# A change to a kernel

A Trainium2 kernel in Tile. Each change is traced through the code before it is run; then its result is given, and at the end why.

## The inputs

From the reference program:

~~~python
kernel_name = 'mk_conv_attn_hybrid_d2_conv_nchw256_c1d509'
~~~

The reference program's inputs, by name, type and shape:

~~~text
x: float32 [8, 256, 32, 32]
L0_conv_wq: float32 [4, 64, 64]
L0_conv_wk: float32 [4, 64, 64]
L0_conv_wv: float32 [4, 64, 64]
L0_conv_w_off_dw: float32 [64, 1, 6, 6]
L0_conv_b_off_dw: float32 [64]
L0_conv_w_off_pw: float32 [2, 64]
L0_conv_cpb_w1: float32 [64, 2]
L0_conv_cpb_b1: float32 [64]
L0_conv_cpb_w2: float32 [64, 64]
L0_conv_cpb_b2: float32 [64]
L0_conv_cpb_w3: float32 [1, 64]
L0_conv_cpb_b3: float32 [1]
L0_conv_w_out: float32 [256, 256]
L0_conv_b_out: float32 [256]
L1_attn_q_weight: float32 [256, 256]
L1_ffn_router_w: float32 [8, 256]
L1_ffn_w1: float32 [8, 256, 256]
L1_ffn_b1: float32 [8, 256]
L1_ffn_w2: float32 [8, 256, 256]
L1_ffn_b2: float32 [8, 256]
~~~

## The kernel

This version passes the check below. Parts that the changes do not touch are left out, as marked.

~~~python
from contextlib import ExitStack
import numpy as np
import concourse.bass as bass
import concourse.tile as tile
from concourse import mybir
from concourse._compat import with_exitstack
F32 = mybir.dt.float32
I32 = mybir.dt.int32
AF = mybir.ActivationFunctionType
ALU = mybir.AluOpType
AX = mybir.AxisListType
PSUM = bass.MemoryType.PSUM
P = 128
C = 256
H = W = 32
N = H * W
NJ = 64
KS = 6
E = 8
Q = 256
EPS = 1e-5
LARGE, SMALL = 256, 128
def tiles_of(slots):
    return (2 * N + E * (slots - 1)) // slots
TILES = tiles_of(SMALL) + 1
ROWS = max(tiles_of(LARGE) * LARGE, TILES * SMALL)
_PAR = [
# ... lines 28 to 31 left out
_CST = [
    ("ident", 128), ("gavg", 128), ("base", 128), ("basef", 128),
    ("gq", 1), ("cx", 1), ("cy", 8), ("rev", 8),
    ("one", 1), ("before", 128), ("full", 8), ("upto", E * E), ("tiles", TILES), ("form", 12),
]
def _columns(spec):
    at, out = 0, {}
    for name, n in spec:
        out[name] = slice(at, at + n)
        at += n
    return out, at
PAR, NPAR = _columns(_PAR)
CST, NCST = _columns(_CST)
STEPS = 128
TURNS = STEPS // 2
def second_form(b, table, n):
    return n % 2 == 1
def in_order(tc, free):
    last, loose = {}, {}
    def after(ins, before):
        tc.add_manual_dep(
            ins, before.name,
            mybir.DependencyInfo(mybir.DependencyClass.NoSync, mybir.DependencyReason.DATA),
            reason="in order",
        )
    for ins in tc.nc.cur_bb.bb.instructions:
        before, others = last.get(ins.engine), loose.setdefault(ins.engine, [])
        if before is not None and (ins.name in free or not others):
            after(ins, before)
        if ins.name in free:
            others.append(ins)
        else:
            for other in others:
                after(ins, other)
            others.clear()
            last[ins.engine] = ins
@with_exitstack
def tile_conv_attn_hybrid(ctx: ExitStack, tc: tile.TileContext, x, par, qw, w1, w2_, cst, out):
    nc = tc.nc
    NB = x.shape[0]
    cpool = ctx.enter_context(tc.tile_pool(name="const", bufs=1))
    one = ctx.enter_context(tc.tile_pool(name="one", bufs=1))
    small = ctx.enter_context(tc.tile_pool(name="small", bufs=2))
    t8 = ctx.enter_context(tc.tile_pool(name="t8", bufs=7))
    t2 = ctx.enter_context(tc.tile_pool(name="t2", bufs=11))
    hpool = ctx.enter_context(tc.tile_pool(name="h", bufs=1))
    w1pool = ctx.enter_context(tc.tile_pool(name="w1", bufs=2))
    w2pool = ctx.enter_context(tc.tile_pool(name="w2", bufs=2))
    abpool = ctx.enter_context(tc.tile_pool(name="ab", bufs=2))
    dram = ctx.enter_context(tc.tile_pool(name="dram", bufs=3, space=bass.MemoryType.DRAM))
    ps_s = ctx.enter_context(tc.tile_pool(name="ps_s", bufs=1, space=PSUM))
    ps_h = ctx.enter_context(tc.tile_pool(name="ps_h", bufs=2, space=PSUM))
    ps_a = ctx.enter_context(tc.tile_pool(name="ps_a", bufs=1, space=PSUM))
    ps_m = ctx.enter_context(tc.tile_pool(name="ps_m", bufs=2, space=PSUM))
    def big(name):
        return t8.tile([P, 2, N], F32, tag="t8", name=name)
    def low(name, shape=(P, 2, Q)):
        return t2.tile(list(shape), F32, tag="t2", name=name)
    def psum(name):
        return ps_m.tile([P, 512], F32, tag="ps", name=name)
    def tokens(name):
        return big(name).rearrange("p a (m d) -> p (a m) d", d=C)
    def acc(name):
        return ps_a.tile([P, 512], F32, tag="acc", name=name)
    attending = sorting = False
    def aside(name):
        return psum(name) if attending else acc(name)
    def xin(b):
        return x[b].rearrange("(k p) h w -> p k (h w)", p=P)
    xb0 = big("xb")
    nc.sync.dma_start(out=xb0, in_=xin(0))
    cs = cpool.tile([P, NCST], F32, name="cs")
    nc.scalar.dma_start(out=cs, in_=cst)
    pr_ = cpool.tile([P, NPAR], F32, name="pr_")
    nc.scalar.dma_start(out=pr_, in_=par)
    qwt = cpool.tile([P, 2, C], F32, name="qwt")
    nc.sync.dma_start(out=qwt, in_=qw.rearrange("(k p) e -> p k e", p=P))
    def par_(name):
        return pr_[:, PAR[name]]
    def cst_(name):
        return cs[:, CST[name]]
# ... lines 113 to 121 left out
    pwf = cpool.tile([P, 4, 32], F32, name="pwf")
    nc.vector.tensor_copy(pwf, pw.unsqueeze(2).to_broadcast([P, 4, 32]))
    frames = [cpool.tile([P, 36, 2, W + 2], F32, name=f"qp{n}") for n in range(2)]
    for qp in frames:
        nc.gpsimd.memset(qp, 0.0)
    c3s = [cpool.tile([P, 2, 2, 16], F32, name=f"c3{n}") for n in range(2)]
    for c3 in c3s:
        nc.gpsimd.memset(c3, 0.0)
    kvd = cpool.tile([P, 2, P], F32, name="kvd")
    nc.gpsimd.memset(kvd, 0.0)
    ncb2 = cpool.tile([P, 1], F32, name="ncb2")
    nc.vector.tensor_scalar(ncb2, par_("cb2"), -1.0, None, ALU.mult)
    lin_ = cpool.tile([P, 2], F32, name="lin_")
    lp = psum("lin")
# ... lines 136 to 138 left out
    lp = psum("lin")
# ... lines 140 to 142 left out
    lin = cpool.tile([P, 2, 12], F32, name="lin")
    nc.vector.tensor_scalar(lin[:, 0], cst_("form"), lp[:, 0:1], None, ALU.mult)
    nc.vector.tensor_scalar(lin[:, 1], cst_("form"), lp[:, 1:2], par_("cb3"), ALU.mult, ALU.add)
    def inside(qp, k, h):
        return qp.rearrange("p (f r) k x -> p r f k x", f=4)[:, 4 * h : 4 * h + 4, :, k, 1 : W + 1]
    def halves(h):
        return slice(h * 512, (h + 1) * 512)
    def quarter(q):
        return slice(q * Q, (q + 1) * Q)
    def run(steps):
        for _ in steps:
            pass
    xss = [nc.dram_tensor(f"xs{n}", [ROWS, C], F32, kind="Internal").ap() for n in range(2)]
    power = cpool.tile([P, 8], F32, name="power")
# ... lines 157 to 160 left out
    run0, run1, run2 = (cpool.tile([P, 14, E], F32, name=f"run{n}") for n in range(3))
# ... lines 162 to 164 left out
    ends = cpool.tile([P, 9], F32, name="ends")
    nc.vector.memset(ends, 0.0)
    def prep(b, xb, st):
        qp = frames[b % 2]
        stats = small.tile([P, 2, 2, 6], F32, name="stats")
        mv = small.tile([P, 2, 2], F32, name="mv")
        for k in range(2):
            for h in range(2):
                nc.vector.bn_stats(stats[:, k, h, :], xb[:, k, halves(h)])
            nc.vector.bn_aggr(mv[:, k, :], stats[:, k, :, :].rearrange("p h s -> p (h s)"))
            yield
        gm = aside("gm")
        nc.tensor.matmul(gm[:, 0:2], lhsT=cst_("gavg"), rhs=mv[:, :, 0], start=True, stop=True)
        gmean = small.tile([P, 2], F32, name="gmean")
        nc.vector.tensor_copy(gmean, gm[:, 0:2])
        dm = small.tile([P, 2], F32, name="dm")
        nc.vector.tensor_sub(dm, mv[:, :, 0], gmean)
        nc.vector.tensor_mul(dm, dm, dm)
        nc.vector.tensor_add(dm, dm, mv[:, :, 1])
        yield
        gv = aside("gv")
        nc.tensor.matmul(gv[:, 0:2], lhsT=cst_("gavg"), rhs=dm, start=True, stop=True)
        grs = small.tile([P, 2], F32, name="grs")
        nc.vector.tensor_scalar(grs, gv[:, 0:2], EPS, None, ALU.add)
        yield
        nc.gpsimd.tensor_tensor(grs, grs, power[:, 0:2], ALU.pow)
        yield
        xn = xb
        for k in range(2):
            nc.vector.tensor_scalar(
                xn[:, k, :], xb[:, k, :], gmean[:, k : k + 1], grs[:, k : k + 1], ALU.subtract, ALU.mult
            )
            yield
        for k in range(2):
            for h in range(2):
                qs = (aside if h else psum)("qs")
                nc.tensor.matmul(qs, lhsT=wq[:, k, :], rhs=xn[:, k, halves(h)], start=True, stop=True)
                nc.scalar.copy(inside(qp, k, h), qs.rearrange("p (r f x) -> p r f x", f=4, x=W))
            yield
        oc = one.tile([P, 16, 8], F32, name="oc")
        dw = par_("dw")
        for t in range(KS * KS):
            ky, kx = divmod(t, KS)
            row = (26, 0, 9, 18, 27, 1)[ky]
            tap = qp[:, row : row + 8].rearrange("p r k x -> p (r k) x")[:, :, kx : kx + 29 : 4]
            if t == 0:
                nc.vector.tensor_scalar(oc, tap, dw[:, 0:1], par_("dwb"), ALU.mult, ALU.add)
            else:
                nc.vector.scalar_tensor_tensor(oc, tap, dw[:, t : t + 1], oc, ALU.mult, ALU.add)
            if t % 3 == 2:
                yield
        nc.scalar.activation(oc, oc, AF.Gelu)
        oa = oc.rearrange("p (y k) x -> p k y x", k=2)
        yield
        op = aside("op")
        for g in range(2):
            for c in range(2):
                nc.tensor.matmul(
                    op.rearrange("p (c k g y x) -> p c k g y x", c=2, k=2, g=2, x=8)[:, c, :, g, :, :],
                    lhsT=pw[:, 2 * g + c : 2 * g + c + 1].to_broadcast([P, P]), rhs=oa, start=True, stop=True,
                )
        opf = psum("opf")
        nc.tensor.matmul(
            opf[:, 0:128].rearrange("p (k y x) -> p k y x", k=2, x=8),
            lhsT=pwf.rearrange("p a x -> p (a x)"), rhs=oa, start=True, stop=True,
        )
        gk = one.tile([P, 640], F32, name="gk")
# ... lines 232 to 234 left out
        for c in range(2):
            gc = gk[:, c * 256 : (c + 1) * 256].rearrange("p (n j) -> p n j", j=NJ)
            nc.vector.scalar_tensor_tensor(
                gc, gc, 4.0, base[:, c * NJ : (c + 1) * NJ].unsqueeze(1).to_broadcast([P, 4, NJ]), ALU.mult, ALU.add
            )
        nc.vector.scalar_tensor_tensor(gk[:, 512:640], gk[:, 512:640], 4.0, cst_("basef"), ALU.mult, ALU.add)
        nc.vector.tensor_scalar(gk, gk, 2.0 / 7.0, -1.0, ALU.mult, ALU.add)
        ft = one.tile([P, 2 * NJ], F32, name="ft")
        nc.vector.tensor_scalar(ft, gk[:, 512:640], -1.0, cst_("gq"), ALU.mult, ALU.add)
        yield
        fl = gk[:, 512:640]
        nc.scalar.activation(fl, ft, AF.Abs)
        nc.scalar.activation(fl, fl, AF.Ln, bias=1.0)
        yield
        nc.vector.tensor_scalar(ft, ft, 0.0, 2.0, ALU.is_ge, ALU.mult)
        nc.vector.scalar_tensor_tensor(ft, ft, -1.0, fl, ALU.add, ALU.mult)
        yield
        fp = aside("fp")
        nc.tensor.transpose(fp[:, 0:128], ft, ident)
        fr = ft.rearrange("p (c f) -> p c f", c=2)
        fpv = fp[:, 0:128].rearrange("p (g c x) -> p c g x", g=2, c=2)
        nc.vector.tensor_copy(fr[:, 0].rearrange("p (g x) -> p g x", g=2), fpv[:, 0])
        nc.vector.tensor_copy(
            fr[:, 1].rearrange("p (h g y) -> p h g y", h=2, g=2),
            fpv[:, 1].rearrange("p g (h y) -> p h g y", h=2),
        )
        fd = dram.tile([2, NJ, P], F32, name="fd")
# ... lines 262 to 270 left out
        yield
        nc.vector.tensor_scalar(gk[:, 0:512], gk[:, 0:512], 1.0, 16.0, ALU.add, ALU.mult)
        yield
        hx = gk[:, 0:256]
        nc.scalar.activation(hx, gk[:, 0:256], AF.Abs, bias=cst_("cx"))
        nc.scalar.activation(hx, hx, AF.Relu, bias=1.0, scale=-1.0)
        wt = big("wt")
        wt = wt.rearrange("p a (t f) -> p (a t) f", f=256)
# ... lines 279 to 281 left out
        yield
        for t in range(0, 10, 2):
            if t:
                w2_ = wt[:, t - 2 : t, :]
                nc.gpsimd.tensor_tensor(w2_, w2_, hx.unsqueeze(1).to_broadcast([P, 2, 256]), ALU.mult)
            if t < 8:
                tp = aside("tp")
                tpv = tp.rearrange("p (t k c) -> p t k c", k=2, c=P)
                for u in range(2):
                    for k in range(2):
                        nc.tensor.transpose(tpv[:, u, k, :], xn[:, k, (t + u) * P : (t + u + 1) * P], ident)
                nc.scalar.copy(xt[:, t : t + 2], tpv)
                for u in (t, t + 1):
                    nc.scalar.activation(wt[:, u, :], gk[:, 256:512], AF.Abs, bias=cy[:, u : u + 1])
                w2_ = wt[:, t : t + 2, :]
                nc.scalar.activation(w2_, w2_, AF.Relu, bias=1.0, scale=-1.0)
            yield
        st["sampled"] = True
        kv = aside("kv")
        for k in range(2):
            for t in range(8):
                nc.tensor.matmul(
                    kv[:, k * P : (k + 1) * P], lhsT=xt[:, t, k, :], rhs=wt[:, t, k * P : (k + 1) * P],
                    start=(t == 0), stop=(t == 7),
                )
        if b == 0:
            yield
        for g in range(2):
            d = slice(g * 64, (g + 1) * 64)
            nc.vector.tensor_copy(
                kvd[d].rearrange("p k (q g m) -> p k q g m", q=4, g=2)[:, :, :, g, :],
                kv[d, 0:256].rearrange("p (k j) -> p k j", k=2)[:, :, d].rearrange("p k (m q) -> p k q m", q=4),
            )
        yield
        kp = aside("kp")
        for k in range(2):
            nc.tensor.matmul(kp[:, k * P : (k + 1) * P], lhsT=wk[:, k, :], rhs=kvd[:, k, :], start=True, stop=True)
        for k in range(2):
            nc.tensor.matmul(
                kp[:, (2 + k) * P : (3 + k) * P], lhsT=kvd[:, k, :], rhs=wv[:, k, :], start=True, stop=True
            )
        kd = small.tile([P, 2, P], F32, name="kd")
        nc.vector.tensor_scalar(kd, kp[:, 0:256].rearrange("p (k j) -> p k j", k=2), 0.125, None, ALU.mult)
        vt = small.tile([P, 2, P], F32, name="vt")
        nc.vector.tensor_copy(vt, kp[:, 256:512].rearrange("p (k j) -> p k j", k=2))
        for kh in range(4):
            ch = c3[:, kh // 2, kh % 2]
            f = 4 * min(b, 2) + kh
            nc.vector.tensor_scalar(ch, ch, lin[:, 0, f : f + 1], lin[:, 1, f : f + 1], ALU.mult, ALU.add)
        st.update(kd=kd, vt=vt, qp=qp, c3=c3)
        yield
    def terms(b, k, h, part):
        number = 4 * k + 2 * h + part
        fd = sts[b]["fd"].rearrange("k (s r) f -> k r s f", r=2)
        ta = abpool.tile([P, 16, 2, 32], F32, name="ta")
        nb = abpool.tile([P, 16, 2, 16], F32, name="nb")
        nc_ = abpool.tile([P, 2, 8, 16], F32, name="nc")
        taf = ta.rearrange("p s g x -> p s (g x)")
        nbf = nb.rearrange("p s g y -> p s (g y)")
        ss = slice(part * 16, (part + 1) * 16)
        for r in range(2):
            rs = slice(64 * r, 64 * r + 64)
            nc.sync.dma_start(out=taf[rs], in_=fd[k, r, ss, 0:64].partition_broadcast(64))
            nc.sync.dma_start(out=nbf[rs], in_=fd[k, r, ss, 64 + 32 * h : 96 + 32 * h].partition_broadcast(64))
        def scale():
            nc.scalar.activation(taf, taf, AF.Identity, bias=par_("cb1"), scale=par_("w1x"))
            nc.vector.tensor_scalar(nbf, nbf, par_("w1y"), -1.0, ALU.mult, ALU.mult)
        def second():
            cps = [psum("cp") for _ in range(2)]
            for r, g in ((0, 0), (1, 1), (0, 1), (1, 0)):
                rs, gs = slice(64 * r, 64 * r + 64), slice(64 * g, 64 * g + 64)
                nc.tensor.matmul(
                    cps[r][gs, 0:128], lhsT=par_("w2")[rs, gs], rhs=nb[rs, 1::2, g, :],
                    start=True, stop=True, tile_position=(64 * r, 64 * g),
                )
            for r in range(2):
                nc.scalar.activation(
                    nc_[:, r].rearrange("p s y -> p (s y)"), cps[r][:, 0:128], AF.Identity, bias=ncb2,
                )
        return (ta, nb, nc_, b, number), scale, second
    def first_layer(terms_, n):
        ta, nb, nc_, of, number = terms_
        h1 = hpool.tile([P, 2, 16, W], F32, name="h1", bufs=6)
        a = ta[:, n].unsqueeze(2).to_broadcast([P, 2, 16, W])
        b = nb[:, n].unsqueeze(3).to_broadcast([P, 2, 16, W])
        if second_form(of, number, n):
            nc.vector.tensor_tensor(h1, a, b, ALU.max)
            return h1, nc_[:, :, n // 2]
        nc.gpsimd.tensor_tensor(h1, a, b, ALU.subtract)
        return h1, None
    def rectify(h1, nc_):
        if nc_ is None:
            nc.scalar.activation(h1, h1, AF.Relu)
    def second_layer(h1, nc_):
        h2p = ps_h.tile([P, 2, 512], F32, tag="h2p", name="h2p")
        for r, g in ((0, 0), (1, 1), (0, 1), (1, 0)):
            rs, gs = slice(64 * r, 64 * r + 64), slice(64 * g, 64 * g + 64)
            nc.tensor.matmul(
                h2p[gs, r, :], lhsT=par_("w2")[rs, gs], rhs=h1[rs, g].rearrange("p y x -> p (y x)"),
                start=True, stop=True, tile_position=(64 * r, 64 * g),
            )
        h2 = hpool.tile([P, 2, 512], F32, name="h2", bufs=6)
# ... lines 384 to 391 left out
    def third_layer(st, k, h, part, h2s):
        if part == 0:
            st["sim"] = ps_s.tile([P, 512], F32, tag="sim", name="sim")
# ... lines 395 to 409 left out
        ss = low("ss", (P, 512))
# ... lines 411 to 415 left out
    def softmax(st, k, h, ss, o, bank):
        ex = low("ex", (P, 4, 128))
        def each_head(src, op, name):
            part = small.tile([P, 32], F32, name=name + "p")
            nc.vector.tensor_reduce(part, src.rearrange("p c (j m) -> p (c j) m", m=16), AX.X, op)
            head = small.tile([P, 8], F32, name=name)
            nc.vector.tensor_reduce(
                head.rearrange("p (c g) -> p c g", g=2),
                part.rearrange("p (c q g) -> p c g q", q=4, g=2), AX.X, op,
            )
            return head
        def combine(src, head, op):
            for c in range(4):
                nc.vector.tensor_tensor(
                    ex[:, c].rearrange("p (q g m) -> p q g m", q=4, g=2),
                    src[:, c].rearrange("p (q g m) -> p q g m", q=4, g=2),
                    head[:, 2 * c : 2 * c + 2].unsqueeze(1).unsqueeze(3).to_broadcast([P, 4, 2, 16]), op,
                )
        def turn(src, name):
            tp = bank(name)
            for i in range(4):
                nc.tensor.transpose(tp[:, i * P : (i + 1) * P], src[:, i * P : (i + 1) * P], ident)
            return tp
        lt = turn(ss, "lt").rearrange("p (c j) -> p c j", j=128)
        combine(lt, each_head(lt, ALU.max, "mx"), ALU.subtract)
        yield False
        nc.scalar.activation(ex, ex, AF.Exp)
        yield True
        sm = each_head(ex, ALU.add, "sm")
        nc.vector.reciprocal(sm, sm)
        combine(ex, sm, ALU.mult)
        yield False
        at = low("at", (P, 512))
        nc.scalar.copy(at, turn(ex.rearrange("p c j -> p (c j)"), "at_"))
        yield False
        ov = bank("ov")
        nc.tensor.matmul(ov, lhsT=st["vt"][:, k, :], rhs=at, start=True, stop=True)
        nc.vector.tensor_copy(o[:, k, halves(h)], ov)
        yield False
    def statistics(src, mv):
        s6 = small.tile([P, 6], F32, name="ls6")
        nc.vector.bn_stats(s6, src)
        nc.vector.bn_aggr(mv, s6)
    def factors(mv, n):
        rs = small.tile([P, n], F32, name="lrs")
        nc.vector.tensor_scalar(rs, mv[:, :, 1], EPS, None, ALU.add)
        sh = small.tile([P, n], F32, name="lsh")
        nc.vector.tensor_scalar(sh, mv[:, :, 0], -1.0, None, ALU.mult)
        yield
        nc.gpsimd.tensor_tensor(rs, rs, power[:, 0:n], ALU.pow)
        nc.gpsimd.tensor_tensor(sh, sh, rs, ALU.mult)
        yield
        return rs, sh
    def normalize(src, dst, m0, by):
        rs, sh = by
        for m in range(rs.shape[1]):
            nc.scalar.activation(
                dst[:, m0 + m, :], src[:, m0 + m, :], AF.Identity, bias=sh[:, m : m + 1], scale=rs[:, m : m + 1]
            )
    def attention(b, st, o, rt):
        nonlocal attending
        x = xres.pop(b)
        x1, tt, tn, qt = None, None, None, None
        def residual_bias(h):
            for k in range(2):
                xh = x[:, k, halves(h)]
                nc.scalar.activation(xh, xh, AF.Identity, bias=par_("bo")[:, k : k + 1])
        def to_query(h):
            nonlocal x1, tt, tn, qt
            if h == 0:
                x1 = tokens("x1")
            for pair in (2 * h, 2 * h + 1):
                wp = psum("wp").rearrange("p (u c) -> p u c", u=2)
                for u in range(2):
                    ts = slice((2 * pair + u) * P, (2 * pair + u + 1) * P)
# ... lines 491 to 502 left out
            mv = small.tile([P, 4, 2], F32, name="lmv")
# ... lines 504 to 534 left out
        xu = dram.tile([N, C], F32, name="xu")
        uns = []
        def finish(q):
            mv = small.tile([P, 2, 2], F32, name="lmv2")
            for u in range(2):
                statistics(x1[:, 2 * q + u, :], mv[:, u, :])
            by = yield from factors(mv, 2)
            normalize(x1, ut, 2 * q, by)
            yield
            tp = psum("bp").rearrange("p (k i) -> p k i", k=2)
            for k in range(2):
                for u in range(2):
                    nc.tensor.transpose(
                        tp[:, k, u * P : (u + 1) * P], ut[:, 2 * q + u, k * P : (k + 1) * P], ident
                    )
            un = low("un")
            nc.scalar.copy(un, tp)
            uns.append(un)
            yield
            pair = slice(2 * q, 2 * q + 2)
            nc.gpsimd.tensor_tensor(x1[:, pair, :], x1[:, pair, :], ut[:, pair, :], ALU.add)
            nc.sync.dma_start(out=xu.rearrange("(m p) c -> p m c", p=P)[:, pair, :], in_=x1[:, pair, :])
            if q % 2:
                lq = psum("lq")
                for k in range(2):
                    for p_ in (q - 1, q):
                        nc.tensor.matmul(
                            lq[32 * p_ : 32 * p_ + 32, 0:Q], lhsT=rw[:, k, :], rhs=uns[p_][:, k, :],
                            start=(k == 0), stop=(k == 1), tile_position=(0, 32 * p_),
                        )
                rows = slice(32 * q - 32, 32 * q + 32)
                nc.scalar.copy(lqs[rows], lq[rows, 0:Q])
                yield
        finishing = []
        def others():
            for f in list(finishing):
                if next(f, f) is f:
                    finishing.remove(f)
        def slots(todo, last):
            sg = None
            for n in range(len(todo) + 1):
                sg_, sg = sg, None
                if n < len(todo):
                    q, mp = todo[n]
                    ap = psum("ap").rearrange("p (u i) -> p u i", u=2)
                    for u in range(2):
                        m0 = (2 * mp + u) * P
                        for k in range(2):
                            nc.tensor.matmul(
                                ap[:, u, :], lhsT=tn[:, k, m0 : m0 + P], rhs=qt[:, k, quarter(q)],
                                start=(k == 0), stop=(k == 1),
                            )
                    sg = low("sg")
                    nc.scalar.activation(sg, ap, AF.Sigmoid)
                if sg_ is not None:
                    q, mp = todo[n - 1]
                    first = n == 1 or todo[n - 2][0] != q
                    end = n == len(todo) or todo[n][0] != q
                    if first:
                        vp = acc("vp").rearrange("p (i c) -> p i c", i=2)
                    for u in range(2):
                        for i in range(2):
                            nc.tensor.matmul(
                                vp[:, i, :], lhsT=sg_[:, u, i * P : (i + 1) * P], rhs=tt[:, 2 * mp + u, :],
                                start=(first and u == 0 and i == 0), stop=(end and u == 1), skip_group_check=True,
                            )
                    if end:
                        xs = x1[:, 2 * q : 2 * q + 2, :]
                        nc.vector.tensor_tensor(xs, xs, vp, ALU.add)
                        if last:
                            finishing.append(finish(q))
                yield
        def upper():
            nonlocal attending
            residual_bias(0)
            yield
            yield from to_query(0)
            attending = True
            yield from slots([(q, mp) for q in range(2) for mp in range(2)], False)
            attending = False
        def rest():
            nonlocal attending, sorting, ut, lqs
            for n, _ in enumerate(softmax(st, 1, 1, st["last"], o, psum)):
                if n == 1:
                    residual_bias(1)
# ... lines 620 to 638 left out
            for n in range(16):
# ... lines 640 to 646 left out
                tc.add_to_no_dep_group(group, sent.ins)
                sents.add(sent.ins.name)
                yield
            rt.update(xs=xs, xu=xu)
            mixtures.append((b, experts(b, rt)))
        return upper(), rest()
    def route(lqs, rt, slots_):
        def wide(a):
            return a.unsqueeze(2).to_broadcast([P, 8, E])
        def held(name, shape, dtype=F32):
            return small.tile(list(shape), dtype, name=name)
        revv = rev.unsqueeze(1).to_broadcast([P, 8, E])
        bank = acc("lp")
        def part(n, size=64):
            a = bank[:, Q + 64 * n : Q + 64 * n + size]
            return a.rearrange("p (m e) -> p m e", e=E) if size == 64 else a
        for c in range(2):
            nc.tensor.transpose(bank[:, c * P : (c + 1) * P], lqs[:, c * P : (c + 1) * P], ident)
        lg = part(0)
        nc.vector.tensor_copy(
            lg.rearrange("p (q c) e -> p q c e", c=2),
            bank[:, 0:Q].rearrange("p (c q e) -> p q c e", c=2, q=4)[:, :, :, 0:E],
        )
        def pick(name):
            m = one.tile([P, 8], F32, name="m" + name)
            nc.vector.tensor_reduce(m, lg, AX.X, ALU.max)
            eq, first = part(1), part(2, 8)
            nc.vector.tensor_tensor(eq, lg, wide(m), ALU.is_equal)
            nc.vector.tensor_tensor(eq, eq, revv, ALU.mult)
            nc.vector.tensor_reduce(first, eq, AX.X, ALU.max)
            oh = one.tile([P, 8, E], F32, name="oh" + name)
            nc.vector.tensor_tensor(oh, wide(first), revv, ALU.is_equal)
            return m, oh
        m1, oh1 = pick("1")
        yield
        nc.vector.scalar_tensor_tensor(lg, oh1, -1e30, lg, ALU.mult, ALU.add)
        m2, oh2 = pick("2")
        nc.vector.tensor_tensor(chosen[:, 0:8], oh1, oh2, ALU.add)
        nc.vector.tensor_tensor(m1, m1, m2, ALU.subtract)
        yield
        ws = [held(f"weight{c}", (P, 8)) for c in range(2)]
        nc.scalar.activation(m1, m1, AF.Tanh, scale=0.5)
        sums = one.tile([P, 9, E], F32, name="sums")
        nc.vector.tensor_tensor(run1[:, 4:13], run0[:, 4:13], run0[:, 3:12], ALU.add)
        nc.vector.tensor_tensor(run2[:, 4:13], run1[:, 4:13], run1[:, 2:11], ALU.add)
        nc.vector.tensor_tensor(sums, run2[:, 4:13], run2[:, 0:9], ALU.add)
        yield
        cnt = psum("cnt")[:, 0:72].rearrange("p (m e) -> p m e", e=E)
        nc.tensor.matmul(cnt, lhsT=cst_("before"), rhs=chosen, start=True, stop=False, skip_group_check=True)
        nc.tensor.matmul(cnt, lhsT=cst_("one").to_broadcast([P, P]), rhs=sums, start=False, stop=True, skip_group_check=True)
        most = N // slots_
        need = bank[:, Q + 64 : Q + 64 + 8 * most].rearrange("p (e n) -> p e n", e=E)
        nc.vector.tensor_tensor(
            need, cnt[:, 8, :].unsqueeze(2).to_broadcast([P, E, most]),
            cst_("full")[:, :: slots_ // SMALL].unsqueeze(1).to_broadcast([P, E, most]), ALU.is_gt,
        )
        many = one.tile([P, E], F32, name="many")
        nc.vector.tensor_reduce(many, need, AX.X, ALU.add)
        nc.vector.tensor_tensor(
            part(1), many.unsqueeze(1).to_broadcast([P, E, E]), cst_("upto").rearrange("p (e f) -> p e f", e=E), ALU.mult
        )
        nc.vector.tensor_reduce(ends[:, 1:9], part(1), AX.X, ALU.add)
        for c in range(2):
            nc.vector.tensor_scalar(ws[c], m1, 0.5 - c, 0.5, ALU.mult, ALU.add)
        yield
        at = part(3)
        nc.vector.scalar_tensor_tensor(
            at, ends[:, 0:8].unsqueeze(1).to_broadcast([P, 8, E]), float(slots_), cnt[:, 0:8, :], ALU.mult, ALU.add
        )
        place = one.tile([P, 2, 8], F32, name="place")
        for c, oh in enumerate((oh1, oh2)):
            nc.vector.tensor_tensor(part(1), at, oh, ALU.mult)
            nc.vector.tensor_reduce(place[:, c], part(1), AX.X, ALU.add)
        slot = held("slot", (P, 2, 8), I32)
        nc.vector.tensor_copy(slot, place)
        yield
        which = bank[:, 0 : TILES * (E - 1)].rearrange("p (t e) -> p t e", e=E - 1)
        nc.vector.tensor_tensor(
            which, ends[:, 1:8].unsqueeze(1).to_broadcast([P, TILES, E - 1]),
            cst_("tiles").unsqueeze(2).to_broadcast([P, TILES, E - 1]), ALU.is_le,
        )
        whose = one.tile([P, TILES], F32, name="whose")
        nc.vector.tensor_reduce(whose, which, AX.X, ALU.add)
        expert = held("expert", (P, TILES), I32)
        nc.vector.tensor_copy(expert, whose)
        yield
        rt.update(slot=slot, expert=expert, w=ws)
    def experts(b, rt):
        xs = rt["xs"]
        slots_ = LARGE if b == NB - 1 else SMALL
        several = LARGE // slots_
        rounds = -(-tiles_of(slots_) // several)
        yv = dram.tile([rounds * LARGE, C], F32, name=f"ys{slots_}")
        rows, tokens_, first, second = {}, {}, {}, {}
        def at(t):
            return slice(t * LARGE, (t + 1) * LARGE)
        def fetch(t):
            rows[t] = low("xl")
            nc.sync.dma_start(out=rows[t], in_=xs[at(t), :].rearrange("(s p) c -> p s c", p=P))
        def weights(t, pool, width, w, name):
            f = pool.tile([P, 2, width], F32, name=name)
            for u in range(several):
                n = t * several + u
                e = nc.sync.value_load(rt["expert"][0:1, n : n + 1], min_val=0, max_val=E - 1)
                nc.sync.dma_start(out=f[:, u, :], in_=w[bass.ds(e, 1)].rearrange("e p c -> (e p) c"))
            return f
# ... lines 753 to 755 left out
        first[0] = weights(0, w1pool, 2 * C + 2, w1, "w1")
        yield
        for n in range(rounds + 2):
# ... lines 759 to 774 left out
            if 1 <= n <= rounds:
# ... lines 776 to 786 left out
                for f in range(2):
                    for u in range(several):
                        us = slice(u * slots_, (u + 1) * slots_)
                        nc.scalar.activation(
                            ht[:, f, us], hp[:, f, us], AF.Gelu, bias=f1[:, u, 2 * C + f : 2 * C + f + 1]
                        )
            if n + 1 < rounds:
                first[n + 1] = weights(n + 1, w1pool, 2 * C + 2, w1, "w1")
            if n < rounds:
                xl = rows.pop(n)
                tp = aside("tp").rearrange("p (k i) -> p k i", k=2)
                for k in range(2):
                    for s in range(2):
                        nc.tensor.transpose(tp[:, k, s * P : (s + 1) * P], xl[:, s, k * P : (k + 1) * P], ident)
                tokens_[n] = xg = low("xg")
                nc.scalar.copy(xg, tp)
            if n < rounds + 1:
                yield
        sums.append((b, combine(b, rt, yv)))
    def combine(b, rt, yv):
        xu, slot = rt["xu"], rt["slot"]
        got, xc = {}, {}
        for n in range(22):
            if n >= 8 and n % 4 == 0:
                xl = xc.pop(n // 4 - 2)
                tp = psum("op").rearrange("p (k i) -> p k i", k=2)
                for k in range(2):
                    for u in range(2):
# ... lines 815 to 836 left out
    class Side:
        def __init__(self, prep_steps):
            self.prep, self.waiting, self.busy, self.left = prep_steps, [], True, True
        def step(self):
            busy = False
            if self.waiting and not (sorting and self.busy):
                busy = self.busy
                self.busy = next(self.waiting[0], None)
                if self.busy is None:
                    self.waiting.pop(0)
                    self.busy = True
            if self.left and not busy and not sorting:
                self.left = next(self.prep, self) is not self
        def finish(self):
            while self.left or self.waiting:
                self.step()
    sts, os_, xres = [{} for _ in range(NB)], {}, {}
    first = prep(0, xb0, sts[0])
    while "fd" not in sts[0]:
        next(first)
    total = NB * STEPS
    table, scale, second = terms(0, 0, 0, 0)
    while "sampled" not in sts[0]:
        next(first)
    scale()
    second()
    h1s = [first_layer(table, n) for n in range(4)]
    for h in h1s:
        rectify(*h)
    run(first)
    h2s, side = [], None
    mains, mixtures, sums = [], [], []
    def place(t):
        b, s = divmod(t, STEPS)
        return b, s // 64, s // 32 % 2
    def logits(t):
        b, k, h = place(t)
        ss = third_layer(sts[b], k, h, t // 4 % 8, h2s[:4])
        del h2s[:4]
        if ss is None:
            return None
        if (k, h) == (0, 0):
            os_[b] = big("o")
        if (k, h) == (1, 1):
            sts[b]["last"] = ss
        else:
            return softmax(sts[b], k, h, ss, os_[b], aside)
    def residual(b):
        xres[b] = big("x")
        nc.sync.dma_start(out=xres[b], in_=xin(b))
    def advance(what):
        for steps in list(what):
            if next(steps[1], what) is what:
                what.remove(steps)
    def mix(b, i):
        of = mixtures[0][0] if mixtures else NB
        if of == b - 2 and b < NB - 1:
            due = i in (24, 26) or i > 26 and i % 2 and i not in (35, 37, 39, 59, 61, 63)
        elif of == b - 3:
            due = i == 9
        else:
            due = b == NB - 1 and (i >= TURNS - 2 if of == b - 1 else of < b and i > 9 and (i % 2 or i % 3 == 0))
        if due:
            step(mixtures)
    def step(what):
        if what and next(what[0][1], what) is what:
            what.pop(0)
    for n in range(NB * TURNS):
        b, i = divmod(n, TURNS)
        if i == 0:
            steps = iter(())
            if b + 1 < NB:
                xb = big("xb")
                nc.sync.dma_start(out=xb, in_=xin(b + 1))
                steps = prep(b + 1, xb, sts[b + 1])
            side = Side(steps)
        if b == 0 and i in (8, 16):
            nc.sync.dma_start(
                out=xss[i // 8 - 1].rearrange("(t p) c -> p t c", p=P),
                in_=zero.unsqueeze(1).to_broadcast([P, ROWS // P, C]),
            )
        if i == 46:
            residual(b)
        coming_ = (n // 8 + 1) * 16
        if coming_ < total and n % 8 == 0:
            b_, k_, h_ = place(coming_)
            coming, scale, second = terms(b_, k_, h_, coming_ // 16 % 2)
        if n % 8 == 6 and coming_ < total:
            table = coming
        new = []
        if n + 2 < NB * TURNS:
            new = [first_layer(table, (2 * n + 4 + r) % 16) for r in range(2)]
        h1s += new
        h2s += [second_layer(*h1s.pop(0)) for _ in range(2)]
        for h in new:
            rectify(*h)
        ready = n % 2 == 0 and n and logits(2 * n - 1)
        if coming_ < total:
            if n % 8 == 3:
                scale()
            elif n % 8 == 4:
                second()
        if i > 4:
            side.step()
        if ready:
            side.waiting.append(ready)
        if i == 0 and b:
            mains.append((b, below))
        elif i == 53:
            above, below = attention(b, sts[b], os_.pop(b), {})
            mains.append((b, above))
        advance(mains)
        mix(b, i)
        step(sums)
        if i == TURNS - 1:
            side.finish()
    logits(total - 1)
    mains.append((b, below))
    n = sorted_ = 0
    while mains:
# ... lines 957 to 967 left out
def _blocks(mats):
    a = np.zeros((P, len(mats) // 2, P), np.float32)
    for n, m in enumerate(mats):
        k, g = divmod(n, 2)
        a[g * 64 : (g + 1) * 64, k, g * 64 : (g + 1) * 64] = m
    return a.reshape(P, -1)
def _params(i):
    def twice(a):
        a = np.asarray(a).reshape(64, -1)
        return np.concatenate([a, a], 0)
# ... lines 978 to 1004 left out
def _constants():
# ... lines 1006 to 1008 left out
    cols = {
# ... lines 1010 to 1012 left out
        "basef": np.tile(grid[(p // 32) % 2], (1, 2)),
# ... lines 1014 to 1021 left out
        "tiles": np.broadcast_to(np.arange(TILES)[None, :], (P, TILES)),
# ... lines 1023 to 1030 left out
def arrays_of(inputs):
    i = {k: np.asarray(v) for k, v in inputs.items()}
    def rows(a):
        return a.reshape(E, 2, P, C).transpose(0, 2, 1, 3).reshape(E, P, 2 * C)
    b1 = i["L1_ffn_b1"].reshape(E, 2, P).transpose(0, 2, 1)
    return {
        "in_x": i["x"], "in_par": _params(i), "in_qw": i["L1_attn_q_weight"],
        "in_w1": np.concatenate([rows(i["L1_ffn_w1"]), b1], 2),
        "in_w2": np.concatenate([rows(i["L1_ffn_w2"]), np.broadcast_to(i["L1_ffn_b2"][:, None], (E, P, C))], 2),
        "in_cst": _constants(),
    }
def kernel(**inputs):
# ... lines 1043 to 1046 left out
    args = [
        nc.dram_tensor(name, a.shape, mybir.dt.from_np(a.dtype), kind="ExternalInput").ap()
        for name, a in arrays.items()
    ]
    out = nc.dram_tensor("out_x", arrays["in_x"].shape, F32, kind="ExternalOutput").ap()
# ... lines 1052 to 1056 left out
~~~

## The check

Each version is built for the chip and then run in the instruction-level simulator with its race detector on. The run must end, and the outputs must be finite and agree with the reference within bounds. A version can fail by a data race, a semaphore race, a deadlock, NaN or inf, wrong values, a read of memory that it has not written, or a refusal by the build. The simulator fills memory that was never written with NaN and refuses most reads of bytes that still belong to an earlier tile. Tile gives a tile its slot at its first write; tiles of one tag take their slots in the order in which the code first writes them, while other ready work may be reordered; a deadlock over slots is found when the kernel is built.

## Change 1, to the kernel above

~~~diff
--- before.py
+++ after.py
@@ -73,7 +73,7 @@
     one = ctx.enter_context(tc.tile_pool(name="one", bufs=1))
     small = ctx.enter_context(tc.tile_pool(name="small", bufs=2))
     t8 = ctx.enter_context(tc.tile_pool(name="t8", bufs=7))
-    t2 = ctx.enter_context(tc.tile_pool(name="t2", bufs=11))
+    t2 = ctx.enter_context(tc.tile_pool(name="t2", bufs=12))
     hpool = ctx.enter_context(tc.tile_pool(name="h", bufs=1))
     w1pool = ctx.enter_context(tc.tile_pool(name="w1", bufs=2))
     w2pool = ctx.enter_context(tc.tile_pool(name="w2", bufs=2))
@@ -91,11 +91,10 @@
         return ps_m.tile([P, 512], F32, tag="ps", name=name)
     def tokens(name):
         return big(name).rearrange("p a (m d) -> p (a m) d", d=C)
-    def acc(name):
-        return ps_a.tile([P, 512], F32, tag="acc", name=name)
-    attending = sorting = False
-    def aside(name):
-        return psum(name) if attending else acc(name)
+    still = ps_a.tile([P, 512], F32, tag="still", name="still")
+    held_nb = still[:, 0:256].rearrange("p (s g y) -> p s g y", g=2, y=16)
+    shared = still[:, 256:512]
+    attending = sorting = convolving = False
     def xin(b):
         return x[b].rearrange("(k p) h w -> p k (h w)", p=P)
     xb0 = big("xb")
@@ -173,7 +172,7 @@
                 nc.vector.bn_stats(stats[:, k, h, :], xb[:, k, halves(h)])
             nc.vector.bn_aggr(mv[:, k, :], stats[:, k, :, :].rearrange("p h s -> p (h s)"))
             yield
-        gm = aside("gm")
+        gm = psum("gm")
         nc.tensor.matmul(gm[:, 0:2], lhsT=cst_("gavg"), rhs=mv[:, :, 0], start=True, stop=True)
         gmean = small.tile([P, 2], F32, name="gmean")
         nc.vector.tensor_copy(gmean, gm[:, 0:2])
@@ -182,7 +181,7 @@
         nc.vector.tensor_mul(dm, dm, dm)
         nc.vector.tensor_add(dm, dm, mv[:, :, 1])
         yield
-        gv = aside("gv")
+        gv = psum("gv")
         nc.tensor.matmul(gv[:, 0:2], lhsT=cst_("gavg"), rhs=dm, start=True, stop=True)
         grs = small.tile([P, 2], F32, name="grs")
         nc.vector.tensor_scalar(grs, gv[:, 0:2], EPS, None, ALU.add)
@@ -197,11 +196,13 @@
             yield
         for k in range(2):
             for h in range(2):
-                qs = (aside if h else psum)("qs")
+                qs = psum("qs")
                 nc.tensor.matmul(qs, lhsT=wq[:, k, :], rhs=xn[:, k, halves(h)], start=True, stop=True)
                 nc.scalar.copy(inside(qp, k, h), qs.rearrange("p (r f x) -> p r f x", f=4, x=W))
             yield
-        oc = one.tile([P, 16, 8], F32, name="oc")
+        nonlocal convolving
+        convolving = True
+        oc = shared[:, 0:128].rearrange("p (y x) -> p y x", x=8)
         dw = par_("dw")
         for t in range(KS * KS):
             ky, kx = divmod(t, KS)
@@ -213,10 +214,11 @@
                 nc.vector.scalar_tensor_tensor(oc, tap, dw[:, t : t + 1], oc, ALU.mult, ALU.add)
             if t % 3 == 2:
                 yield
-        nc.scalar.activation(oc, oc, AF.Gelu)
-        oa = oc.rearrange("p (y k) x -> p k y x", k=2)
-        yield
-        op = aside("op")
+        oa = one.tile([P, 2, 8, 8], F32, name="oa")
+        nc.scalar.activation(oa.rearrange("p k y x -> p y k x"), oc.rearrange("p (y k) x -> p y k x", k=2), AF.Gelu)
+        convolving = False
+        yield
+        op = psum("op")
         for g in range(2):
             for c in range(2):
                 nc.tensor.matmul(
@@ -249,7 +251,7 @@
         nc.vector.tensor_scalar(ft, ft, 0.0, 2.0, ALU.is_ge, ALU.mult)
         nc.vector.scalar_tensor_tensor(ft, ft, -1.0, fl, ALU.add, ALU.mult)
         yield
-        fp = aside("fp")
+        fp = psum("fp")
         nc.tensor.transpose(fp[:, 0:128], ft, ident)
         fr = ft.rearrange("p (c f) -> p c f", c=2)
         fpv = fp[:, 0:128].rearrange("p (g c x) -> p c g x", g=2, c=2)
@@ -285,7 +287,7 @@
                 w2_ = wt[:, t - 2 : t, :]
                 nc.gpsimd.tensor_tensor(w2_, w2_, hx.unsqueeze(1).to_broadcast([P, 2, 256]), ALU.mult)
             if t < 8:
-                tp = aside("tp")
+                tp = psum("tp")
                 tpv = tp.rearrange("p (t k c) -> p t k c", k=2, c=P)
                 for u in range(2):
                     for k in range(2):
@@ -297,7 +299,7 @@
                 nc.scalar.activation(w2_, w2_, AF.Relu, bias=1.0, scale=-1.0)
             yield
         st["sampled"] = True
-        kv = aside("kv")
+        kv = psum("kv") if b else ps_h.tile([P, 2, 512], F32, tag="h2p", name="h2p")[:, 0, :]
         for k in range(2):
             for t in range(8):
                 nc.tensor.matmul(
@@ -313,7 +315,7 @@
                 kv[d, 0:256].rearrange("p (k j) -> p k j", k=2)[:, :, d].rearrange("p k (m q) -> p k q m", q=4),
             )
         yield
-        kp = aside("kp")
+        kp = psum("kp")
         for k in range(2):
             nc.tensor.matmul(kp[:, k * P : (k + 1) * P], lhsT=wk[:, k, :], rhs=kvd[:, k, :], start=True, stop=True)
         for k in range(2):
@@ -358,13 +360,16 @@
                 nc.scalar.activation(
                     nc_[:, r].rearrange("p s y -> p (s y)"), cps[r][:, 0:128], AF.Identity, bias=ncb2,
                 )
-        return (ta, nb, nc_, b, number), scale, second
+        def hold(half):
+            nc.scalar.copy(held_nb[:, 4 * half : 4 * half + 4], nb[:, 8 * half + 1 : 8 * half + 8 : 2])
+        return (ta, nb, nc_, b, number), scale, second, hold
     def first_layer(terms_, n):
         ta, nb, nc_, of, number = terms_
         h1 = hpool.tile([P, 2, 16, W], F32, name="h1", bufs=6)
         a = ta[:, n].unsqueeze(2).to_broadcast([P, 2, 16, W])
         b = nb[:, n].unsqueeze(3).to_broadcast([P, 2, 16, W])
         if second_form(of, number, n):
+            b = held_nb[:, n // 2].unsqueeze(3).to_broadcast([P, 2, 16, W])
             nc.vector.tensor_tensor(h1, a, b, ALU.max)
             return h1, nc_[:, :, n // 2]
         nc.gpsimd.tensor_tensor(h1, a, b, ALU.subtract)
@@ -473,7 +478,6 @@
                 dst[:, m0 + m, :], src[:, m0 + m, :], AF.Identity, bias=sh[:, m : m + 1], scale=rs[:, m : m + 1]
             )
     def attention(b, st, o, rt):
-        nonlocal attending
         x = xres.pop(b)
         x1, tt, tn, qt = None, None, None, None
         def residual_bias(h):
@@ -571,9 +575,8 @@
                 if next(f, f) is f:
                     finishing.remove(f)
         def slots(todo, last):
-            sg = None
+            sgs = []
             for n in range(len(todo) + 1):
-                sg_, sg = sg, None
                 if n < len(todo):
                     q, mp = todo[n]
                     ap = psum("ap").rearrange("p (u i) -> p u i", u=2)
@@ -584,25 +587,27 @@
                                 ap[:, u, :], lhsT=tn[:, k, m0 : m0 + P], rhs=qt[:, k, quarter(q)],
                                 start=(k == 0), stop=(k == 1),
                             )
+                if n and n % 2 == 0:
+                    q = todo[n - 1][0]
+                    vp = psum("vp").rearrange("p (i c) -> p i c", i=2)
+                    for s in range(2):
+                        for u in range(2):
+                            for i in range(2):
+                                nc.tensor.matmul(
+                                    vp[:, i, :], lhsT=sgs[s][:, u, i * P : (i + 1) * P],
+                                    rhs=tt[:, 2 * todo[n - 2 + s][1] + u, :],
+                                    start=(s == u == i == 0), stop=(s == u == 1), skip_group_check=True,
+                                )
+                    sgs.clear()
+                if n < len(todo):
                     sg = low("sg")
                     nc.scalar.activation(sg, ap, AF.Sigmoid)
-                if sg_ is not None:
-                    q, mp = todo[n - 1]
-                    first = n == 1 or todo[n - 2][0] != q
-                    end = n == len(todo) or todo[n][0] != q
-                    if first:
-                        vp = acc("vp").rearrange("p (i c) -> p i c", i=2)
-                    for u in range(2):
-                        for i in range(2):
-                            nc.tensor.matmul(
-                                vp[:, i, :], lhsT=sg_[:, u, i * P : (i + 1) * P], rhs=tt[:, 2 * mp + u, :],
-                                start=(first and u == 0 and i == 0), stop=(end and u == 1), skip_group_check=True,
-                            )
-                    if end:
-                        xs = x1[:, 2 * q : 2 * q + 2, :]
-                        nc.vector.tensor_tensor(xs, xs, vp, ALU.add)
-                        if last:
-                            finishing.append(finish(q))
+                    sgs.append(sg)
+                if n and n % 2 == 0:
+                    xs = x1[:, 2 * q : 2 * q + 2, :]
+                    nc.vector.tensor_tensor(xs, xs, vp, ALU.add)
+                    if last and (n == len(todo) or todo[n][0] != q):
+                        finishing.append(finish(q))
                 yield
         def upper():
             nonlocal attending
@@ -656,10 +661,11 @@
         def held(name, shape, dtype=F32):
             return small.tile(list(shape), dtype, name=name)
         revv = rev.unsqueeze(1).to_broadcast([P, 8, E])
-        bank = acc("lp")
+        assert not convolving
         def part(n, size=64):
-            a = bank[:, Q + 64 * n : Q + 64 * n + size]
+            a = shared[:, 64 * n : 64 * n + size]
             return a.rearrange("p (m e) -> p m e", e=E) if size == 64 else a
+        bank = psum("lp")
         for c in range(2):
             nc.tensor.transpose(bank[:, c * P : (c + 1) * P], lqs[:, c * P : (c + 1) * P], ident)
         lg = part(0)
@@ -695,7 +701,7 @@
         nc.tensor.matmul(cnt, lhsT=cst_("before"), rhs=chosen, start=True, stop=False, skip_group_check=True)
         nc.tensor.matmul(cnt, lhsT=cst_("one").to_broadcast([P, P]), rhs=sums, start=False, stop=True, skip_group_check=True)
         most = N // slots_
-        need = bank[:, Q + 64 : Q + 64 + 8 * most].rearrange("p (e n) -> p e n", e=E)
+        need = shared[:, 64 : 64 + 8 * most].rearrange("p (e n) -> p e n", e=E)
         nc.vector.tensor_tensor(
             need, cnt[:, 8, :].unsqueeze(2).to_broadcast([P, E, most]),
             cst_("full")[:, :: slots_ // SMALL].unsqueeze(1).to_broadcast([P, E, most]), ALU.is_gt,
@@ -706,13 +712,13 @@
             part(1), many.unsqueeze(1).to_broadcast([P, E, E]), cst_("upto").rearrange("p (e f) -> p e f", e=E), ALU.mult
         )
         nc.vector.tensor_reduce(ends[:, 1:9], part(1), AX.X, ALU.add)
-        for c in range(2):
-            nc.vector.tensor_scalar(ws[c], m1, 0.5 - c, 0.5, ALU.mult, ALU.add)
-        yield
         at = part(3)
         nc.vector.scalar_tensor_tensor(
             at, ends[:, 0:8].unsqueeze(1).to_broadcast([P, 8, E]), float(slots_), cnt[:, 0:8, :], ALU.mult, ALU.add
         )
+        yield
+        for c in range(2):
+            nc.vector.tensor_scalar(ws[c], m1, 0.5 - c, 0.5, ALU.mult, ALU.add)
         place = one.tile([P, 2, 8], F32, name="place")
         for c, oh in enumerate((oh1, oh2)):
             nc.vector.tensor_tensor(part(1), at, oh, ALU.mult)
@@ -720,7 +726,7 @@
         slot = held("slot", (P, 2, 8), I32)
         nc.vector.tensor_copy(slot, place)
         yield
-        which = bank[:, 0 : TILES * (E - 1)].rearrange("p (t e) -> p t e", e=E - 1)
+        which = shared[:, 0 : TILES * (E - 1)].rearrange("p (t e) -> p t e", e=E - 1)
         nc.vector.tensor_tensor(
             which, ends[:, 1:8].unsqueeze(1).to_broadcast([P, TILES, E - 1]),
             cst_("tiles").unsqueeze(2).to_broadcast([P, TILES, E - 1]), ALU.is_le,
@@ -794,7 +800,7 @@
                 first[n + 1] = weights(n + 1, w1pool, 2 * C + 2, w1, "w1")
             if n < rounds:
                 xl = rows.pop(n)
-                tp = aside("tp").rearrange("p (k i) -> p k i", k=2)
+                tp = psum("tp").rearrange("p (k i) -> p k i", k=2)
                 for k in range(2):
                     for s in range(2):
                         nc.tensor.transpose(tp[:, k, s * P : (s + 1) * P], xl[:, s, k * P : (k + 1) * P], ident)
@@ -855,11 +861,13 @@
     while "fd" not in sts[0]:
         next(first)
     total = NB * STEPS
-    table, scale, second = terms(0, 0, 0, 0)
+    table, scale, second, hold = terms(0, 0, 0, 0)
     while "sampled" not in sts[0]:
         next(first)
     scale()
     second()
+    for half in range(2):
+        hold(half)
     h1s = [first_layer(table, n) for n in range(4)]
     for h in h1s:
         rectify(*h)
@@ -880,7 +888,7 @@
         if (k, h) == (1, 1):
             sts[b]["last"] = ss
         else:
-            return softmax(sts[b], k, h, ss, os_[b], aside)
+            return softmax(sts[b], k, h, ss, os_[b], psum)
     def residual(b):
         xres[b] = big("x")
         nc.sync.dma_start(out=xres[b], in_=xin(b))
@@ -920,7 +928,7 @@
         coming_ = (n // 8 + 1) * 16
         if coming_ < total and n % 8 == 0:
             b_, k_, h_ = place(coming_)
-            coming, scale, second = terms(b_, k_, h_, coming_ // 16 % 2)
+            coming, scale, second, hold = terms(b_, k_, h_, coming_ // 16 % 2)
         if n % 8 == 6 and coming_ < total:
             table = coming
         new = []
@@ -936,6 +944,9 @@
                 scale()
             elif n % 8 == 4:
                 second()
+                hold(0)
+            elif n % 8 == 6:
+                hold(1)
         if i > 4:
             side.step()
         if ready:
~~~

### Trace

1. The diff, hunk by hunk.
- `t2` goes from 11 to 12 slots of 2 KiB per partition.
- `acc` and `aside` are removed. `ps_a` holds one lasting bank, `still`: `held_nb` is columns 0:256, `shared` is columns 256:512.
- `gm`, `gv`, `qs`, `op`, `fp`, `tp`, `kp` move to tag `ps` (2 slots).
- `oc` moves to PSUM, `shared[:, 0:128]`; Gelu writes a new SBUF tile `oa`.
- `kv` is `ps` for b > 0 and an `h2p` tile for b = 0.
- New `hold(half)` copies odd rows of `nb` into `held_nb`; the max form of `first_layer` reads `held_nb`.
- `slots` builds `vp` in `ps` from two `sg` tiles, every second step.
- `route`: `bank` is `ps`; `part`, `need`, `which` live in `shared`; `at` moves before the yield.
- `experts` `tp` and the side `softmax` use `ps`.
- `hold` is called twice in the prologue, at `n % 8 == 4` and at `n % 8 == 6`.

2. Removed names. Does a left-out block still call `aside` or `acc`? `rest`, `experts`, `combine`, `to_query`, `second_layer` and `third_layer` are partly left out and are not guessed at. Every printed use is replaced. `upper` declares `nonlocal attending` itself, so dropping the outer declaration is harmless.

3. `nonlocal convolving` stands mid-function in `prep`, directly above `convolving = True`, the first use of the name there. That is legal Python.

4. PSUM space: `ps_s` 1 bank, `ps_h` 2 × 2, `ps_a` 1, `ps_m` 2, total 8 as before. SBUF gains 2 KiB from `t2`; `oa` (512 B) replaces `oc` (512 B). The total cannot be formed, since the tile shapes of several pools are left out, so room for that 2 KiB is unproved.

5. Operand legality. The Trainium skill, "PSUM — Partial Sum Buffer", allows a VectorE instruction one tensor input from PSUM and requires 4-byte writes.
- `scalar_tensor_tensor(oc, tap, dw, oc)`: `tap` is SBUF, `oc` the single PSUM input, written as fp32.
- `tensor_tensor(h1, a, b, ALU.max)`: `a` from `ta` in SBUF, `b` from PSUM.
- The GpSimd branch keeps `b = nb[:, n]`, SBUF.
- `need` reads `cnt` and `cst_("full")` (SBUF); `at` reads `ends` (SBUF) and `cnt`; `part(1), at, oh` has `oh` in SBUF.
- The offset matmuls read `oa`, which is SBUF, not `oc`.
No instruction takes two PSUM tensors.

6. Layout of `oa`. The old view was `p (y k) x -> p k y x`. The new activation maps `oc[p, y, k, x]` to `oa[p, k, y, x]` through the `p y k x` view on both sides; each side has three free dims. The values match.

7. `hold` indices. Half 0 copies `nb[:, 1:8:2]` = rows 1, 3, 5, 7 to slots 0..3; half 1 copies rows 9, 11, 13, 15 to slots 4..7. Row n sits at slot n // 2, which `first_layer` reads. Each call follows `scale()`: prologue order is `scale`, `second`, `hold`; in the loop `scale` is at 3, `hold` at 4 and 6.

8. Is a slot overwritten before the current table has read it? Turn n issues rows `(2n+4+r) % 16`. Prologue: rows 1, 3 (slots 0, 1). n=0: row 5, slot 2. n=1: slot 3. n=2: row 9, slot 4. n=3: slot 5. n=4: row 13, slot 6, then `hold(0)` writes 0..3, all read already. n=5: row 15, slot 7. n=6: `table = coming`, row 1 reads slot 0 of the new table, then `hold(1)` writes 4..7. n=7: slot 1; n=8, 9: slots 2, 3; n=10: slot 4, written at n=6; n=12: `hold(0)` again. In the last block `coming_ < total` is false, no `hold` runs and the slots keep the last table. `hold` is rebound at `n % 8 == 0`, so both halves belong to the coming table. The schedule is exact.

9. Bank sharing. ScalarE writes `held_nb` and reads `oc` while VectorE reads and writes the same bank. All views belong to the single tile `still`, and Tile serializes two engines on the same bank of a tensor. TensorE never touches `still`, so written-bits play no part.

10. Do `oc` and `route` overlap in `shared`? `oc` covers 0:128, as do `part(0)` and `part(1)`. `assert not convolving` guards only the entry of `route`. `Side.step` advances `prep` only under `not sorting`; where `sorting` is set is left out of `rest`. Counting yields before the convolution: 2+1+1+1+2+2 = 9, steps begin at i = 5, so the convolution runs from about i = 14 onward, later when softmax steps block it. `below` joins `mains` at i = 0; its length up to `route` is not printed. The flag `sorting` and the assert together are the guard, and whether the assert holds cannot be settled from printed lines.

11. Inside `route`. `need` covers 64:128 at most (`most` ≤ 8). `at` is `part(3)`, 192:256. `which` covers 0 : 24·7 = 168, with `TILES` = (2048 + 8·127)//128 + 1 = 24; it is written after `place` has consumed `part(1)` and lies clear of `at`. `bank` is read by the copy into `lg` before the first yield. `cnt` now has its last read, by `at`, ahead of the yield, so no `ps` slot is held across steps. `ws` reads `m1`, untouched in between.

12. `ps` lifetimes with two slots. `op` and `opf` are two live tiles; their readers (lines 232 to 234) come before the next printed yield. `kv` crosses a yield only under `if b == 0`, where `second()` takes both `ps` slots; hence the `h2p` tile, released in `run(first)` before any `second_layer`. In `softmax`, `lt` is consumed before `yield False`, and `at_` and `ov` within their steps.

13. `slots`. n=0, 1: `ap`, sigmoid, `sgs` holds two. n=2: `ap` takes one slot, `vp` the other; `vp` uses `todo[0]` and `todo[1]`, both q = 0. `q` is reset to `todo[n-1][0]`, so `xs` is the right quarter. The sigmoid frees `ap`, the add frees `vp`, both in that step. n=4: `vp` only, from `todo[2]`, `todo[3]`. `start` is set on the first matmul alone; i = 1 finds cleared bits and overwrites, later ones add. A quarter with four `mp` gets two separate adds, and `finish` is queued once `todo[n][0] != q`. The `todo` of `rest` is left out; pairing needs even runs per q. Three `sg` tiles may overlap instead of two, which the twelfth `t2` slot covers.

14. Weighing. No printed line shows a certain fault. Possible ones, in order: a build refusal (SBUF growth or the assert), a slot deadlock on `ps` or `t2` from left-out steps, wrong values from overlap in `shared`. The riskiest new access is the read of `held_nb[:, n // 2]`, closed by `hold(0)` at `n % 8 == 4` and `hold(1)` at `n % 8 == 6`. The forecast is a pass.

Verdict before the run: it passes the check (chance of passing: 70 in 100).

### Result

The version passed the check. It also gave the right result on a Trainium2 chip.

## Why change 1 passed

A near version deadlocked:

~~~text
DeadlockException: Deadlock detected!
Tile cp_320 (needed by I-322, InstMatmult from kernel.py::355) is waiting for a slot of tag 'ps' of pool 'ps_m' (bufs=2); all of that tag's slots are held by cp_319, kv_300.
Tile ta_570 (needed by I-573, InstDMACopy from kernel.py::346) is waiting for a slot of tag 'ta' (without tag= or offset=, a tile's tag is its name) of pool 'ab' (bufs=2); all of that tag's slots are held by ta_248, ta_356.
If the tiles on a line above must be live at the same time, raise bufs= for their tag or give some of them another tag.
  line 1063, in kernel: with tile.TileContext(nc) as tc:
~~~

From that version to this one:

~~~diff
--- before.py
+++ after.py
@@ -74,5 +74,5 @@
     small = ctx.enter_context(tc.tile_pool(name="small", bufs=2))
     t8 = ctx.enter_context(tc.tile_pool(name="t8", bufs=7))
-    t2 = ctx.enter_context(tc.tile_pool(name="t2", bufs=11))
+    t2 = ctx.enter_context(tc.tile_pool(name="t2", bufs=12))
     hpool = ctx.enter_context(tc.tile_pool(name="h", bufs=1))
     w1pool = ctx.enter_context(tc.tile_pool(name="w1", bufs=2))
@@ -300,5 +300,5 @@
             yield
         st["sampled"] = True
-        kv = psum("kv")
+        kv = psum("kv") if b else ps_h.tile([P, 2, 512], F32, tag="h2p", name="h2p")[:, 0, :]
         for k in range(2):
             for t in range(8):
@@ -713,11 +713,11 @@
         )
         nc.vector.tensor_reduce(ends[:, 1:9], part(1), AX.X, ALU.add)
-        for c in range(2):
-            nc.vector.tensor_scalar(ws[c], m1, 0.5 - c, 0.5, ALU.mult, ALU.add)
-        yield
         at = part(3)
         nc.vector.scalar_tensor_tensor(
             at, ends[:, 0:8].unsqueeze(1).to_broadcast([P, 8, E]), float(slots_), cnt[:, 0:8, :], ALU.mult, ALU.add
         )
+        yield
+        for c in range(2):
+            nc.vector.tensor_scalar(ws[c], m1, 0.5 - c, 0.5, ALU.mult, ALU.add)
         place = one.tile([P, 2, 8], F32, name="place")
         for c, oh in enumerate((oh1, oh2)):
~~~

Removing `acc` puts `kv` under tag `ps`, which has 2 slots. The rule comes from the code and the message: a tag cannot hold more live tiles than `bufs`, and Tile finds such a cycle while building.

The prologue stops `prep` at the yield before `st["sampled"] = True`, resumes once more so that the `kv` matmuls are issued, and stops at `if b == 0: yield`. `second()` then takes two `ps` tiles, `cps = [psum("cp") for _ in range(2)]`, and writes both before reading either. With `kv = psum("kv")` that makes three live tiles, as the message says: `cp_320` waits while `cp_319` and `kv_300` hold both slots. `cp_319` is read after the TensorE matmul that is stuck. The VectorE copies that free `kv` are issued in `run(first)`, likely ordered behind work that needs `second()`; the message does not name that edge. The `ta` line likely follows from the stall.

Before the change, `kv` of b = 0 sat in the separate `acc` bank. Now `kv = psum("kv") if b else ps_h.tile(...)` gives b = 0 an `h2p` slot, free because no `second_layer` has been issued. For b > 0 no yield separates the matmuls from the copies.

The move of `at` above the yield keeps `cnt` from holding a `ps` slot across a step; its effect alone, and that of the twelfth `t2` slot: not run. The deadlocked version gave no program.

The trace in hindsight. Step 12 decided it: it tied the `if b == 0` yield and the two slots taken by `second()` to the `h2p` tile, the same three tiles of tag `ps` that the near version's message names. Step 11 caught the moved read of `cnt`. Step 14 ranked the `held_nb` read as riskiest, while the near version broke on `ps` slots. Steps 2 and 10 rested on left-out lines; step 12 assumed that the left-out lines read `op` and `opf`; step 13 depended on the unprinted `todo` of `rest`. The pass settles the SBUF room of step 4, the assert of step 10 and the pairing of step 13.

To carry over. When PSUM tiles of interleaved generators are merged into one tag, list each tile whose last read comes after a yield and is ordered behind the code issued in the gap, and add the tiles of that tag that this code must hold at once; the sum must not exceed `bufs`.
